# A change to a kernel

A Trainium2 kernel in raw Bass. Each change is traced through the code before it is run; then its result is given, and at the end why.

## The inputs

The reference program's inputs, by name, type and shape:

~~~text
x: float32 [8, 512, 512]
ctx_512: float32 [8, 64, 128]
L0_xattn_Wq: float32 [512, 512]
L0_xattn_Wkv_expand: float32 [1024, 128]
L0_xattn_Wout: float32 [512, 512]
L0_ffn_router_w: float32 [8, 512]
L0_ffn_wg: float32 [8, 512, 256]
L0_ffn_wu: float32 [8, 512, 256]
L0_ffn_wd: float32 [8, 256, 512]
L0_ffn_sg_w: float32 [512, 256]
L0_ffn_sg_b: float32 [256]
L0_ffn_su_w: float32 [512, 256]
L0_ffn_su_b: float32 [256]
L0_ffn_sd_w: float32 [256, 512]
L0_ffn_sd_b: float32 [512]
~~~

## The kernel

This version passes the check below. Parts that the changes do not touch are left out, as marked.

~~~python
import concourse.bass as bass
from concourse import mybir
from contextlib import ExitStack
F32 = mybir.dt.float32
F16 = mybir.dt.float16
I32 = mybir.dt.int32
U32 = mybir.dt.uint32
ALU = mybir.AluOpType
ACT = mybir.ActivationFunctionType
AX = mybir.AxisListType
P = 128
B, S, H = 8, 512, 512
NH, HD = 16, 32
SK, L = 64, 128
E, I = 8, 256
C = H // P
CI = I // P
# ... lines 18 to 37 left out
GU = C * 2 * I
WE = GU + CI * H
PIECE = 512
PIECES = WE // PIECE
EXPERT_PARTS = ((0, GU // 2), (GU // 2, GU // 2), (GU, WE - GU))
W_UP = 2.0 ** 14
X_UP = 2.0 ** 11
P_UP = 2.0 ** 14
KV_UP = 2.0 ** 6
Q_DOWN = 2.0 ** -20
XW = 1.0 / (X_UP * W_UP)
M_CTX, M_WK, M_WV, M_WQ, M_WO, M_R, M_GU, M_DOWN, M_BIAS = range(9)
N_MAG = 9
# ... lines 51 to 58 stand in the diff
    xn_dram = nc.dram_tensor("normed_tokens", [TOKENS, ROW], F32, kind="Internal").ap()
    xT_dram = nc.dram_tensor("normed_turned", [TOKENS, 2 * H], F16, kind="Internal").ap()
    mag_dram = nc.dram_tensor("magnitudes", [E * P * 3], F32, kind="Internal").ap()
    stack = ExitStack()
    with stack:
        def sb(name, shape, dt=F32):
            return stack.enter_context(nc.sbuf_tensor(name, shape, dt))
        def sem(name):
            return stack.enter_context(nc.semaphore(name))
        exp_all = sb("exp_all", [P, WE // 2 + E * WE])
        exp_raw = exp_all[:, WE // 2:]
        w_exp = exp_all[:, 0:E * WE].bitcast(F16).rearrange("p (e v w) -> p e v w", e=E, v=2)
        stage = exp_all[:, 4 * WE:]
        at = 0
        staged = []
        for n in (B * 2 * SK, 512, 512, C * H, C * H, WE, C * E):
            staged.append(stage[:, at:at + n])
            at += n
        ctx_sb, wk_sb, wv_sb, wq_raw, wo_raw, sh_raw, r_raw = staged
        ctx_sb = ctx_sb.rearrange("p (b d k) -> p b d k", b=B, d=2)
        w_sh = sb("w_sh", [P, 2, WE], F16)
        w_q = sb("w_q", [P, 2, C * H], F16)
        w_o = sb("w_o", [P, 2, C * H], F16)
        w_r = sb("w_r", [P, 2, C * E], F16)
        sizes = (C * B * SK, B * PAIRS * HD, C * HPC * SK, PAIRS * 2 * VW)
        kv_store = sb("kv_store", [P, sum(sizes)])[:, :]
        k_all, v_all, k_bd, v_bd = [kv_store[:, sum(sizes[:n]):sum(sizes[:n + 1])].bitcast(F16) for n in range(4)]
        k_all = k_all.rearrange("p (v c k) -> p v c k", v=2, c=C)
        v_all = v_all.rearrange("p (v b r d) -> p v b r d", v=2, b=B, r=PAIRS)
        k_bd = k_bd.rearrange("p (v c h k) -> p v c h k", v=2, c=C, h=HPC)
# ... lines 89 to 99 left out
        mag_diag = sb("mag_diag", [MAGS, 3, MAGS])
        ones_rows = sb("ones_rows", [MAGS, P])
        pow2 = sb("pow2", [P, N_MAG])
        inv2 = sb("inv2", [P, N_MAG])
        sc = sb("sc", [P, N_SC])
# ... lines 105 to 111 left out
        xn1T = sb("xn1T", [P, 2, C, P], F16)
        qT = sb("qT", [P, 2, C, P], F16)
# ... lines 114 to 116 left out
        attnT = sb("attnT", [P, 2, C, P], F16)
# ... lines 118 to 120 left out
        xn2T = sb("xn2T", [P, 2, C, P], F16)
# ... lines 122 to 127 left out
        piece = sb("piece", [P, PIECE])
# ... lines 129 to 171 left out
        xgT = [a.rearrange("p (v c q) -> p v c q", v=2, c=C) for a in (
# ... lines 173 to 185 left out
        waits_met = sem("waits_met")
        ctx_in, wq_in, wo_in, wsh_in, bias_in = [sem(n) for n in ("ctx_in", "wq_in", "wo_in", "wsh_in", "bias_in")]
        const_made, const_ready, kv_zeroed = sem("const_made"), sem("const_ready"), sem("kv_zeroed")
        mags_ready, mags_turned, diag_ready, mags_spread, maxima_read, scale_chain, scales_ready = [sem(n) for n in (
            "mags_ready", "mags_turned", "diag_ready", "mags_spread", "maxima_read", "scale_chain", "scales_ready")]
        wq_hi, wq_split, wo_split, wsh_split = [sem(n) for n in ("wq_hi", "wq_split", "wo_split", "wsh_split")]
        k_mm, k_hi, k_split, v_mm, v_hi, v_split, k_bd_ready, v_bd_ready = [sem(n) for n in (
            "k_mm", "k_hi", "k_split", "v_mm", "v_hi", "v_split", "k_bd_ready", "v_bd_ready")]
        expert_in, e_mags, e_mags_stored, e_mags_back, e_chain, e_scales_ready, piece_hi, piece_split = [
            sem(n) for n in ("expert_in", "e_mags", "e_mags_stored", "e_mags_back", "e_chain", "e_scales_ready",
                             "piece_hi", "piece_split")]
        xa_loaded = [sem(f"xa_loaded{i}") for i in range(2)]
        xr_loaded = [sem(f"xr_loaded{i}") for i in range(2)]
        ln_chain = [sem("ln1_chain"), sem("ln2_chain")]
        ln_var = [sem("ln1_var"), sem("ln2_var")]
        ln_eps = [sem("ln1_eps"), sem("ln2_eps")]
        ln_pow = [sem("ln1_pow"), sem("ln2_pow")]
        ln_rstd = [sem("ln1_rstd"), sem("ln2_rstd")]
        xn1_ready, xn1T_mm, xn1T_hi, xn1T_ready, q_mm, qT_hi, qT_ready = [sem(n) for n in (
            "xn1_ready", "xn1T_mm", "xn1T_hi", "xn1T_ready", "q_mm", "qT_hi", "qT_ready")]
        scores_mm, max_ready, shifted, probs_ready = [sem(n) for n in ("scores_mm", "max_ready", "shifted", "probs_ready")]
        probsT_mm, probsT_hi, probsT_ready, av_mm, recip_ready, attn_ready = [sem(n) for n in (
            "probsT_mm", "probsT_hi", "probsT_ready", "av_mm", "recip_ready", "attn_ready")]
        attnT_mm, attnT_hi, attnT_ready, proj_mm, x1_ready, x1b_ready = [sem(n) for n in (
            "attnT_mm", "attnT_hi", "attnT_ready", "proj_mm", "x1_ready", "x1b_ready")]
        xn2_ready, xn2_hi, xn2_parts, xn2_turned, xT_stored, router_mm, logits_ready, logits_stored, base_stored = [
            sem(n) for n in ("xn2_ready", "xn2_hi", "xn2_parts", "xn2_turned", "xT_stored", "router_mm",
# ... lines 213 to 219 stand in the diff
        gather_ready, add_ready, experts_ready, tables_ready = [sem(n) for n in (
            "gather_ready", "add_ready", "experts_ready", "tables_ready")]
        adds_ready, add_turn = sem("adds_ready"), sem("add_turn")
        y_added = [sem(f"y_added{i}") for i in range(2)]
        gathered = [sem(f"gathered{i}") for i in range(4)]
        shared_in = [sem(f"shared_in{i}") for i in range(4)]
        base_back = [sem(f"base_back{i}") for i in range(Y_RING)]
        y_stored = [sem(f"y_stored{i}") for i in range(Y_RING)]
        xg_mm, xgT_hi, xgT_ready, gate_mm, up_mm, silu_ready, hid_ready, hidT_hi, hidT_ready = [
            sem(n) for n in ("xg_mm", "xgT_hi", "xgT_ready", "gate_mm", "up_mm", "silu_ready", "hid_ready", "hidT_hi", "hidT_ready")]
        last_mm, last_hi, last_ready = sem("last_mm"), sem("last_hi"), sem("last_ready")
        parts_hi, parts_ready, hid_turned = sem("parts_hi"), sem("parts_ready"), [sem(f"hid_turned{i}") for i in range(4)]
        wo_scaled, wsh_scaled = sem("wo_scaled"), sem("wsh_scaled")
        hot_at_ready, hot_hi_ready = sem("hot_at_ready"), sem("hot_hi_ready")
        down_mm, y_w_made, y_w_ready, y_ready = [sem(n) for n in (
            "down_mm", "y_w_made", "y_w_ready", "y_ready")]
        def live(tile):
            return not isinstance(tile, int) or 0 <= tile < T
        def wait(eng, semaphore, value):
            if not isinstance(value, int) or value > 0:
# ... lines 240 to 255 left out
        def entry_amid(tile, entry):
            if isinstance(tile, int) and tile > T + 1:
# ... lines 258 to 262 left out
        def ranked(n):
            return n - T if T <= n < ENTRIES else None
        def found(e):
            return None if isinstance(e, int) and not 0 <= e < E else e
        def pieces_at(b, j):
            e = found(b - 3 if j == 0 else b - 2)
            return (None, ()) if e is None or j == 1 else (e, ((4, 5), None, (0, 1), (2, 3))[j])
        def raw_piece(e, k):
            return exp_raw[:, bass.ds(e * WE + k * PIECE, PIECE)]
        def split_piece(e, v, k):
# ... lines 273 to 279 stand in the diff
            blocks = ((b, a, 2),) if z == a + 1 else ((b, a, 1), (b + 1, z, 1))
            for h in range(2):
                rows = slice(SK * h, SK * h + SK)
                for first, at, k in blocks:
                    yield rows, v_all[rows, v, first:first + k, :, :], psum[rows, at:at + k, :].rearrange(
                        "p b (r h d) -> p b r h d", h=2, d=HD)[:, :, :, h, :]
        block = stack.enter_context(nc.Block())
        @block.sync
        def _(sp):
            def load_x(tile, j):
# ... lines 290 to 294 left out
            def load_expert(e, n):
                start, size = EXPERT_PARTS[n]
                wait(sp, expert_in, 16 * (3 * e + n))
                sp.dma_start(exp_raw[:, bass.ds(e * WE + start, size)],
# ... lines 299 to 308 left out
            def step(b, j):
                tile = TPB * b + j
                t3, t5, t6 = tile - 3, tile - 5, tile - 6
                if j == 0 and found(b - 2) is not None:
                    from_dram(b - 2)
                if live(tile + 1) and not (isinstance(b, int) and (b, j) == (0, 0)):
                    load_x(tile + 1, j + 1)
                if live(t3):
                    load_again(t3, j + 1)
# ... lines 318 to 325 left out
                if j == 2 and isinstance(b, int) and b == 2:
# ... lines 327 to 330 left out
                    sp.wait_ge(v_split, VALUE_PARTS)
# ... lines 332 to 382 left out
            sp.dma_start(r_raw, routerT).then_inc(wo_in, 16)
            sp.dma_start(wo_raw, woT).then_inc(wo_in, 16)
            sp.dma_start(sh_raw, shared).then_inc(wsh_in, 16)
# ... lines 386 to 426 left out
        def _(pool):
# ... lines 428 to 457 left out
            def low_piece(e, k):
                pool.wait_ge(piece_hi, 2 * (e * PIECES + k + 1))
                plain(pool)
                pool.tensor_tensor(split_piece(e, 1, k), piece[:, :], split_piece(e, 0, k),
                                   ALU.subtract).then_inc(piece_split, 1)
            def low_weights(dst, scaled, start, size, done):
                pool.tensor_tensor(dst[:, 1, start:start + size], scaled[:, start:start + size],
                                   dst[:, 0, start:start + size], ALU.subtract).then_inc(done, 1)
            def more_weights(tile):
# ... lines 467 to 474 stand in the diff
                    pool.wait_ge(wsh_scaled, 2)
                    low_weights(w_r, r_raw, 0, C * E, wsh_split)
                if tile in (7, 8, 9):
                    for k in range(2 * tile - 14, 2 * tile - 12):
                        pool.wait_ge(wsh_scaled, 2 * (k + 2))
                        low_weights(w_sh, sh_raw, k * PIECE, PIECE, wsh_split)
            def batch_keys(b):
                for h in range(HPC):
                    rows = slice(HD * h, HD * h + HD)
# ... lines 484 to 494 left out
            def step(b, j):
                tile = TPB * b + j
                t2, t3, t4, t5, t6 = [tile - n for n in range(2, 7)]
# ... lines 498 to 500 left out
                if isinstance(tile, int):
                    more_weights(tile)
                if j == 3 and live(t3) and not (isinstance(t3, int) and t3 == 0):
                    wait(pool, av_mm, t3)
                    if isinstance(t3, int):
                        pool.wait_ge(v_split, VALUE_PARTS)
                    pool.wait_ge(ln_rstd[0], tile + 1)
                    batch_values(b)
                if live(t5):
                    pool.wait_ge(xn2_hi, t5 + 1)
                    if j == 3:
                        wait(pool, v_bd_ready, 2 * (b + 1) if live(t3) else 0)
# ... lines 513 to 517 left out
                if j == 1 and live(t2 + 1):
                    wait(pool, scores_mm, t2 + 1)
                    if isinstance(b, int) and b == 0:
# ... lines 521 to 530 left out
                if live(t4):
# ... lines 532 to 534 left out
                    if isinstance(t4, int) and t4 == 0:
# ... lines 536 to 598 left out
        def _(act):
            def copy(dst, src, scale, done):
                act.activation(dst, src, ACT.Copy, scale=scale).then_inc(done, 1)
            def high_values(n):
                act.wait_ge(v_mm, n + 1)
                for rows, dst, src in value_parts(0, n):
                    copy(dst, src, sc[rows, S_V:S_V + 1], v_hi)
            def row_sums(col, src):
                act.activation(hidT[:, :, :, :, :].rearrange("p n v c q -> p (n v c q)")[:, 0:src.shape[-1]], src, ACT.Abs,
                               accum_out=mags[:, col:col + 1]).then_inc(sums_ready, 1)
            def first_weights():
                act.wait_ge(wo_in, 32)
# ... lines 611 to 621 stand in the diff
                here = slice(start, start + size)
# ... lines 623 to 638 stand in the diff
            def expert_sums(e, n):
                act.wait_ge(expert_in, 16 * (3 * e + n + 1))
                wait(act, e_mags, 3 * e + n)
                if n == 0:
                    wait(act, e_mags_stored, 16 * e)
                start, size = EXPERT_PARTS[n]
                plain(act)
                act.activation(sums_out, exp_raw[:, bass.ds(e * WE + start, size)], (ACT.Square, ACT.Square, ACT.Abs)[n],
                               accum_out=emag[:, n:n + 1]).then_inc(e_mags, 1)
            def high_piece(e, k):
                which = 0 if k < GU // PIECE else 1
                esc_now = esc[:, bass.ds(e, 1), which]
                act.wait_ge(e_scales_ready, e + 1)
                wait(act, piece_split, e * PIECES + k)
                plain(act)
                copy(split_piece(e, 0, k), raw_piece(e, k), esc_now, piece_hi)
                copy(piece[:, :], raw_piece(e, k), esc_now, piece_hi)
            def step(b, j):
                tile = TPB * b + j
                t1, t2, t3, t4, t5, t6 = [tile - n for n in range(1, 7)]
                e, pieces = pieces_at(b, j)
# ... lines 660 to 665 stand in the diff
                if live(t3):
                    for n in range(2):
                        act.wait_ge(probsT_mm, 2 * t3 + n + 1)
                        copy(probsT_flat[:, 4 * P * n:4 * P * n + 4 * P], bank(n), P_UP, probsT_hi)
                if live(t1) and not (isinstance(t1, int) and t1 == 0):
                    turn_first(t1)
                if live(t5):
                    act.wait_ge(ln_rstd[1], t5 + 1)
                    wait(act, xn2_stored[(j + 1) % 2], 16 * (TPB // 2 * b + (j - 5) // 2))
                    act.activation(xn2[:, (j + 1) % 2, 0:H], x1, ACT.Identity, bias=rstd[:, 1, 2:3],
                                   scale=rstd[:, 1, 1:2]).then_inc(xn2_ready, 1)
                if live(t5):
                    act.wait_ge(xn2_ready, t5 + 1)
                    wait(act, xn2_turned, 16 * t5)
                    copy(xn2p[:, 0, :], xn2[:, (j + 1) % 2, 0:H], 1.0, xn2_hi)
                if isinstance(t2, int) and t2 == 0:
                    high_values(1)
                if live(tile):
# ... lines 684 to 691 stand in the diff
                    act.wait_ge(router_mm, t6 + 1)
                    wait(act, logits_ready, t6 - 1)
                    copy(logit_terms[:, j % 2, :], psum[:, 6, 0:2 * E], sc[:, S_R:S_R + 1], terms_ready)
                if pieces:
                    high_piece(e, pieces[0])
                entry_amid(tile, entry)
                measured = found(b - 1)
                if measured is not None and j == 1:
                    expert_sums(measured, 0)
                    expert_sums(measured, 1)
                if live(t2):
# ... lines 703 to 709 stand in the diff
                    high_piece(e, pieces[1])
                if isinstance(b, int) and (b, j) == (0, 0):
                    turn_first(0)
                    first_weights()
            def hot_tokens(quad):
                act.wait_ge(hot_at_ready, quad + 1)
                for i in range(4):
                    tok = 4 * quad + i
                    copy(hot_hi[quad % 2][:, :, i, :], hot_hi[quad % 2][:, :, i, :], token_no[:, tok:tok + 1], hot_hi_ready)
            def entry(n):
# ... lines 720 to 733 left out
                if elive(m):
                    wait(act, hid_ready, m)
                    if tm is None:
                        act.wait_ge(gate_mm, m + 1)
                        for o in range(CI):
                            ins = act.activation(silu_g[:, o * P:(o + 1) * P], psum[:, GATE_BANK[m % 2], o * P:(o + 1) * P],
                                                 ACT.Silu, bias=sh_bias[:, o:o + 1], scale=sc[:, S_GU:S_GU + 1])
# ... lines 741 to 743 left out
                        copy(flat(hidT[:, m % 4, 0, :, :]), hid[:, :], sc[:, S_HID:S_HID + 1], hidT_hi)
# ... lines 745 to 756 left out
        def _(dve):
            links = [0]
            def link(ins):
                links[0] += 1
                ins.then_inc(scale_chain, 1)
                dve.wait_ge(scale_chain, links[0])
            def magnitude(col, src):
                dve.tensor_reduce(mags[:, col:col + 1], src, AX.X, ALU.max, apply_absolute_value=True).then_inc(mags_ready, 1)
            def largest(group):
                a, z = GROUPS[group - 1]
                n = z - a
                dve.wait_ge(mags_turned, group)
                link(dve.tensor_reduce(mag_max[0:n, group - 1:group], psum[0:n, MAG_BANK[group - 1], 0:P], AX.X, ALU.max))
                dve.tensor_scalar(mag_diag[0:n, group - 1, 0:n], ident[0:n, 0:n], mag_max[0:n, group - 1:group], None,
                                  ALU.mult).then_inc(diag_ready, 1)
            def spread_maxima(group):
                a, z = GROUPS[group - 1]
                dve.wait_ge(mags_spread, group)
                dve.tensor_scalar(maxima[:, a:z], psum[:, MAG_BANK[group - 1], P:P + z - a], TINY, None, ALU.max
                                  ).then_inc(maxima_read, 1)
            def powers(group):
                a, z = GROUPS[group - 1]
                dve.wait_ge(maxima_read, group)
                link(dve.tensor_scalar(pow2[:, a:z].bitcast(I32), maxima[:, a:z].bitcast(I32), 0x7F800000, None,
                                       ALU.bitwise_and))
                link(dve.tensor_scalar(inv2[:, a:z].bitcast(I32), pow2[:, a:z].bitcast(I32), -1.0, float(0x7F000000),
                                       ALU.mult, ALU.add))
            def col(table, n):
                return table[:, n:n + 1]
            def low(dst, src, scale, high, done):
                dve.scalar_tensor_tensor(dst, src, scale, high, ALU.mult, ALU.subtract).then_inc(done, 1)
            def first_weights():
                dve.wait_ge(wq_in, 16)
                magnitude(M_WQ, wq_raw)
                turn_first(0)
                dve.wait_ge(ctx_in, 64)
                magnitude(M_CTX, staged[0])
                magnitude(M_WK, wk_sb)
                magnitude(M_WV, wv_sb)
# ... lines 796 to 802 stand in the diff
                link(dve.tensor_scalar(col(sc, S_EXP), col(pow2, M_WK), col(pow2, M_CTX), SCALE * XW / (Q_DOWN * KV_UP),
                                       ALU.mult, ALU.mult))
                link(dve.tensor_scalar(col(sc, S_EXP), col(sc, S_EXP), col(pow2, M_WQ), None, ALU.mult))
            def late_scales():
                spread_maxima(2)
                powers(2)
                link(dve.tensor_scalar(col(sc, S_X1), col(pow2, M_WV), col(pow2, M_CTX), 1.0 / (KV_UP * W_UP),
                                       ALU.mult, ALU.mult))
                link(dve.tensor_scalar(col(sc, S_X1), col(sc, S_X1), col(pow2, M_WO), None, ALU.mult))
                link(dve.tensor_scalar(col(sc, S_R), col(pow2, M_R), XW, None, ALU.mult))
                dve.tensor_scalar(inv2[:, M_WO:M_GU], inv2[:, M_WO:M_GU], W_UP, None, ALU.mult).then_inc(scales_ready, 1)
            def low_values(n):
                for i, ((rows, dst, src), (_, high, _)) in enumerate(zip(value_parts(1, n), value_parts(0, n))):
                    dve.wait_ge(v_hi, VALUE_PAIRS[n][2] + i + 1)
                    low(dst, src, sc[rows, S_V:S_V + 1], high, v_split)
            def first_splits():
                for half in range(2):
                    here = slice(half * C * H // 2, (half + 1) * C * H // 2)
                    dve.wait_ge(wq_hi, half + 1)
                    low(w_q[:, 1, here], wq_raw[:, here], col(sc, S_TMP), w_q[:, 0, here], wq_split)
                largest(2)
                dve.wait_ge(k_hi, 1)
# ... lines 825 to 831 stand in the diff
            def second_magnitudes():
# ... lines 833 to 839 stand in the diff
                powers(3)
                link(dve.tensor_scalar(col(sc, S_GU), col(pow2, M_GU), XW, None, ALU.mult))
                link(dve.tensor_scalar(col(sc, S_TMP2), col(pow2, M_BIAS), 2.0, None, ALU.mult))
                link(dve.scalar_tensor_tensor(col(sc, S_TMP2), col(pow2, M_GU), 2.0 ** 10, col(sc, S_TMP2),
                                              ALU.mult, ALU.add))
                g, inv_g = col(sc, S_BASE), col(sc, S_HID)
                link(dve.tensor_scalar(g.bitcast(I32), col(sc, S_TMP2).bitcast(I32), 0x7F800000, None, ALU.bitwise_and))
                link(dve.tensor_scalar(inv_g.bitcast(I32), g.bitcast(I32), -1.0, float(0x7F000000), ALU.mult, ALU.add))
                link(dve.tensor_scalar(inv_g, inv_g, inv_g, 2.0 ** 13, ALU.mult, ALU.mult))
                link(dve.tensor_scalar(inv_g, inv_g, col(sc, S_GU), None, ALU.mult))
                link(dve.tensor_scalar(sh_bias[:, CI:2 * CI], sh_bias[:, CI:2 * CI], col(inv2, M_GU), X_UP * W_UP,
                                       ALU.mult, ALU.mult))
                link(dve.tensor_scalar(g, g, g, 2.0 ** -13 / W_UP, ALU.mult, ALU.mult))
                link(dve.tensor_scalar(g, g, col(pow2, M_DOWN), None, ALU.mult))
                dve.tensor_scalar(inv2[:, M_GU:N_MAG], inv2[:, M_GU:N_MAG], W_UP, None, ALU.mult).then_inc(scales_ready, 1)
# ... lines 855 to 861 left out
            def expert_scales(e, n):
# ... lines 863 to 884 left out
                if n == 6:
                    dve.tensor_scalar(esc[:, bass.ds(e, 1), :].rearrange("p o n -> p (o n)"), i2, W_UP, None, ALU.mult
                                      ).then_inc(e_scales_ready, 1)
            def step(b, j):
                tile = TPB * b + j
                t1, t2, t3, t4 = [tile - n for n in range(1, 5)]
                e = found(b - 1)
                scaled = found(b - 2) if j == 1 else None
                begun = found(b - 2) if j == 0 else None
                if live(tile):
                    dve.wait_ge(xa_loaded[j % 2], 16 * (TPB // 2 * b + j // 2 + 1))
                    stage_stats(0, x_in[:, j % 2, 0:H], tile)
                if live(tile):
                    join_stats(0, tile)
# ... lines 899 to 904 stand in the diff
                                      ALU.subtract).then_inc(attnT_ready, 1)
                if live(t3):
                    for n in range(2):
                        dve.wait_ge(probsT_hi, 2 * t3 + n + 1)
                        low(probsT_flat[:, 8 * P + 4 * P * n:8 * P + 4 * P * n + 4 * P], bank(n), P_UP,
                            probsT_flat[:, 4 * P * n:4 * P * n + 4 * P], probsT_ready)
                if scaled is not None:
                    expert_scales(scaled, 2)
# ... lines 913 to 919 stand in the diff
                if live(t2):
                    dve.wait_ge(scores_mm, t2 + 1)
                    wait(dve, probsT_mm, 2 * t2)
                    scores = bank(2, 2).rearrange("p (h k) -> p h k", k=SK)
                    dve.tensor_reduce(head_max[:, :], scores, AX.X, ALU.max).then_inc(max_ready, 1)
                if scaled is not None:
                    expert_scales(scaled, 4)
                if live(t2):
                    dve.wait_ge(max_ready, t2 + 1)
                    dve.tensor_tensor(probs[:, :, :], scores, head_max[:, :, None].to_broadcast([P, NH, SK]),
                                      ALU.subtract).then_inc(shifted, 1)
                if isinstance(b, int) and (b, j) == (1, 1):
# ... lines 932 to 938 stand in the diff
                    dve.wait_ge(proj_mm, t4 + 1)
                    dve.wait_ge(xr_loaded[j % 2], 16 * (TPB // 2 * b + j // 2 - 1))
                    wait(dve, x1b_ready, t4)
                    wait(dve, xn2_ready, t4)
                    dve.scalar_tensor_tensor(x1, bank(4), col(sc, S_X1), x_in[:, 2 + j % 2, 0:H], ALU.mult,
                                             ALU.add).then_inc(x1_ready, 1)
                    dve.wait_ge(x1_ready, t4 + 1)
                    stage_stats(1, x1, t4)
                if begun is not None:
# ... lines 948 to 950 left out
                if live(t3):
                    dve.wait_ge(av_mm, t3 + 1)
# ... lines 953 to 956 left out
                if live(t3):
                    dve.wait_ge(recip_ready, t3 + 1)
                    wait(dve, attnT_mm, t3)
                    dve.tensor_tensor(attn[:, :, :].rearrange("p (n q) d -> p n q d", n=2), av[:, :, :, 0:HD],
                                      recip[:, :].rearrange("p (n q) -> p n q", n=2)[:, :, :, None].to_broadcast(
                                          [P, 2, NH // 2, HD]), ALU.mult).then_inc(attn_ready, 1)
                if scaled is not None:
                    expert_scales(scaled, 6)
                if isinstance(b, int) and (b, j) == (0, 0):
                    first_weights()
# ... lines 967 to 973 stand in the diff
                if isinstance(b, int) and (b, j) == (1, 1):
                    second_scales()
            route_links = [0]
            def then(ins):
                route_links[0] += 1
                ins.then_inc(route_chain, 1)
                dve.wait_ge(route_chain, route_links[0])
            def by_te(a):
                return a.rearrange("p (t e) -> p t e", **te)
# ... lines 983 to 990 left out
            within, first, lo, hi = [picked[:, n, :, :] for n in (1, 2, 3, 4)]
            exp_f = small[:, 4 * T:4 * T + SLOTS]
            one_expert = y_scale_at
            def pick(values, oneh):
                then(dve.tensor_reduce(best, values, AX.X, ALU.max))
                then(dve.tensor_tensor(by_te(eq), values, over_e(best), ALU.is_equal))
# ... lines 997 to 1024 left out
            def route_places(k, oneh):
# ... lines 1026 to 1028 left out
                then(dve.tensor_reduce(first[:, k, :], by_te(selected), AX.X, ALU.add))
            def route_digits():
# ... lines 1031 to 1035 left out
                then(dve.tensor_tensor(hi, hi, first, ALU.add))
# ... lines 1037 to 1060 left out
            def route_experts():
# ... lines 1062 to 1068 left out
                then(dve.scalar_tensor_tensor(e_scales[:, 2, :], p_gu, 2.0 ** 3 / W_UP, p_gu, ALU.mult, ALU.mult))
# ... lines 1070 to 1111 left out
            def entry(n):
# ... lines 1113 to 1136 left out
                if elive(m):
                    dve.wait_ge(silu_ready, m + 1)
                    dve.wait_ge(up_mm, m + 1)
                    if tm is None:
                        wait(dve, hidT_ready, m)
                        up = psum[:, UP_BANK[m % 2], 0:I]
                        for o in range(CI):
                            here = slice(o * P, (o + 1) * P)
                            ins = dve.scalar_tensor_tensor(hid[:, here], up[:, here], sh_bias[:, CI + o:CI + o + 1],
# ... lines 1146 to 1149 left out
                        low(flat(hidT[:, m % 4, 1, :, :]), hid[:, :], col(sc, S_HID), flat(hidT[:, m % 4, 0, :, :]), hidT_ready)
# ... lines 1151 to 1157 left out
                if kd is not None:
                    k, tk = kd, ranked(kd)
                    dve.wait_ge(down_mm, k + 1)
                    if tk is None:
                        dve.wait_ge(base_back[k % Y_RING], 16 * (k // Y_RING + 1))
                        dve.scalar_tensor_tensor(y[:, k % Y_RING, :], bank(DOWN_BANK[k % 2]), col(sc, S_BASE),
# ... lines 1164 to 1174 left out
        def _(pe):
# ... lines 1176 to 1180 left out
            def product(dst, lhsT, rhs, n, done=None):
                for c in range(n):
                    for a, z in PASSES:
                        last = pe.matmul(dst, lhsT(a, c), rhs(z, c), start=(c == 0 and a == z == 0),
                                         stop=(c == n - 1 and a == 1))
                if done is not None:
                    last.then_inc(done, 1)
            def chunks(t4):
                return lambda v, c: t4[:, v, c, :]
            def columns(w, width, first=0):
# ... lines 1191 to 1200 stand in the diff
                n = z - a
                pe.wait_ge(diag_ready, group)
                pe.matmul(psum[:, MAG_BANK[group - 1], P:P + n], ones_rows[0:n, :], mag_diag[0:n, group - 1, 0:n],
                          start=True, stop=True).then_inc(mags_spread, 1)
            def values(n):
                for i in range(2):
                    last = pe.matmul(bank(value_banks(n)[i]), ctx_sb[:, 2 * VALUE_PAIRS[n][0] + i, :, :].rearrange(
                        "p d k -> p (d k)"), wv_sb, start=True, stop=True)
                last.then_inc(v_mm, 1)
# ... lines 1210 to 1216 stand in the diff
                                     ctx_sb[:, :, 0, :], start=True, stop=True)
                last.then_inc(k_mm, 1)
                turn_magnitudes(2)
                pe.wait_ge(scales_ready, 1)
                values(0)
            def turn_first(tile):
                if isinstance(tile, int) and tile == 1:
                    pe.wait_ge(v_split, 2)
                pe.wait_ge(xn1_ready, tile + 1)
                wait(pe, xn1T_ready, tile)
                transposes(bank(7), xn1[:, :], C, xn1T_mm)
            pe.wait_ge(const_ready, 4)
            def turned(dst, xT, weights, n, done):
                for o in range(n):
                    for c in range(C):
                        for a, z in PASSES:
                            last = pe.matmul(dst[:, o * P:(o + 1) * P], weights(a, c, o), xT[:, z, c, :],
                                             start=(c == 0 and a == z == 0), stop=(c == C - 1 and a == 1))
                last.then_inc(done, 1)
            def step(b, j):
                tile = TPB * b + j
                t1, t2, t3, t4, t5, t6 = [tile - n for n in range(1, 7)]
                if live(t2):
                    pe.wait_ge(xn1T_ready, t2 + 1)
                    wait(pe, qT_ready, t2)
                    if isinstance(b, int) and (b, j) == (1, 2):
                        pe.wait_ge(maxima_read, 3)
                    if isinstance(t2, int) and t2 == 0:
                        pe.wait_ge(wq_split, 2)
# ... lines 1246 to 1274 stand in the diff
                    for c in range(C):
                        dst = psum[:, 2 + c // 2, (c % 2) * 2 * P:(c % 2) * 2 * P + 2 * P]
                        for a, z in PASSES:
                            last = pe.matmul(dst, qT[:, a, c, :], k_bd[:, z, c, :, :].rearrange("p h k -> p (h k)"),
                                             start=(a == z == 0 and (j != 2 or c % 2 == 0)), stop=(a == 1 and j != 2))
                        if j == 2 and c % 2 == 1:
# ... lines 1281 to 1289 stand in the diff
                    pe.wait_ge(xn2_turned, 16 * (t6 + 1))
                    wait(pe, terms_ready, t6)
                    if isinstance(t6, int) and t6 == 0:
                        pe.wait_ge(wsh_split, 1)
                    both_parts = w_r[:, :, :].rearrange("p v (c e) -> p c v e", c=C)
                    for c in range(C):
                        for a in ((0, 1), (1, 0))[c == C - 1]:
                            if a == 0:
                                last = pe.matmul(psum[:, 6, 0:2 * E].rearrange("p (v e) -> p v e", v=2), xn2T[:, 0, c, :],
                                                 both_parts[:, c, :, :], start=(c == 0), stop=(c == C - 1))
                            else:
                                last = pe.matmul(psum[:, 6, 0:E], xn2T[:, 1, c, :], w_r[:, 0, c * E:(c + 1) * E],
                                                 start=False, stop=False)
                    last.then_inc(router_mm, 1)
                if live(t4):
                    pe.wait_ge(attnT_ready, t4 + 1)
                    if isinstance(t4, int) and t4 == 0:
                        pe.wait_ge(wo_split, 4)
                    product(bank(4), chunks(attnT), columns(w_o, H), C, proj_mm)
                if isinstance(b, int) and (b, j) == (1, 1):
                    spread_magnitudes(3)
                if live(t3):
                    pe.wait_ge(probsT_ready, 2 * (t3 + 1))
# ... lines 1313 to 1320 left out
                if isinstance(b, int) and (b, j) == (0, 0):
# ... lines 1322 to 1342 left out
            def expert_part(e, v, first, size):
                return w_exp[:, bass.ds(e, 1), v, first:first + size].rearrange("p o w -> p (o w)")
            def entry(n):
# ... lines 1346 to 1351 left out
                if t is not None:
                    pe.wait_ge(gathered[t % 4], 16 * (t // 4 + 1))
                    wait(pe, xgT_ready, t - 1)
                    transposes(bank(XG_BANK[t % 2]), x_in[:, t % 4, :], C, xg_mm)
                if elive(m):
# ... lines 1357 to 1365 left out
                    else:
                        pe.wait_ge(xgT_ready, tm + 1)
                        e = expert_now[tm % 4]
                        product(bank(GU_BANK[m % 2]), chunks(xgT[m % 4]),
                                lambda v, c: expert_part(e, v, c * 2 * I, 2 * I), C, up_mm)
# ... lines 1371 to 1375 left out
                if k is not None:
# ... lines 1377 to 1386 left out
                    if tk is None:
                        product(bank(DOWN_BANK[k % 2]), chunks(hidT[:, k % 4]), columns(w_sh, H, GU), CI, down_mm)
                    else:
                        e = expert_now[tk % 4]
                        product(bank(DOWN_BANK[k % 2]), chunks(hidT[:, tk % 4]),
                                lambda v, c: expert_part(e, v, GU + c * H, H), CI, down_mm)
# ... lines 1393 to 1430 left out
~~~

## The check

Each version is built for the chip and then run in the instruction-level simulator with its race detector on. The run must end, and the outputs must be finite and agree with the reference within bounds. A version can fail by a data race, a semaphore race, a deadlock, NaN or inf, wrong values, a read of memory that it has not written, or a refusal by the build. The simulator fills memory that was never written with NaN and refuses most reads of bytes that still belong to an earlier tile. The race detector takes semaphore waits and drains, with what follows from them, as order. Queue order serves between TensorE's matmuls and transposes, except in the row-tile case below; on another engine it does not order a compute instruction's write after an earlier compute instruction's read, whatever the distance. It also counts as data races, when nothing orders them, two engines on one PSUM bank and 32-partition quadrant, reads included; two matmuls from different row tiles of one tiling mode into one bank and quadrant; and two Pool instructions in which different Q7 cores both read or both write the same 16 partitions, the cores being counted from each operand's start partition. A wait on an engine's compute instruction covers its earlier compute instructions. Most reads of SBUF or PSUM bytes last written under another tensor's name are refused, padding included.

## Change 1, to the kernel above

~~~diff
--- before.py
+++ after.py
@@ -51,8 +51,8 @@
 GROUPS = ((M_CTX, M_WO), (M_WO, M_GU), (M_GU, N_MAG))
 MAGS = M_WO
 MAG_BANK = (6, 4, 5)
-VALUE_PAIRS = ((0, 6, 0), (3, 2, 2), (1, 4, 4), (2, 4, 8))
-VALUE_PARTS = 12
+VALUE_PAIRS = ((0, 6, 0), (3, 0, 2), (1, 2, 4), (2, 2, 6))
+VALUE_PARTS = 8
 (S_K, S_V, S_EXP, S_X1, S_GU, S_HID, S_BASE, S_R, S_TMP, S_TMP2) = range(10)
 N_SC = 10
 def xattn_moe(nc, x, ctxT, wqT, wkT, wvT, woT, routerT, experts, shared, sh_b, sd_b, out):
@@ -213,7 +213,7 @@
                              "logits_ready", "logits_stored", "base_stored")]
         xn2_stored = [sem(f"xn2_stored{i}") for i in range(2)]
         terms_ready = sem("terms_ready")
-        sums_ready = sem("sums_ready")
+        sums_ready, wq_scale_ready = sem("sums_ready"), sem("wq_scale_ready")
         route_const, route_chain, both_ready, rank_mm = [sem(n) for n in (
             "route_const", "route_chain", "both_ready", "rank_mm")]
         hot_ready, hot_used = sem("hot_ready"), sem("hot_used")
@@ -273,7 +273,7 @@
             return w_exp[:, bass.ds(e, 1), v, k * PIECE:(k + 1) * PIECE].rearrange("p o w -> p (o w)")
         def value_banks(n):
             first = VALUE_PAIRS[n][1]
-            return (first, 6 if first == 4 else first + 1)
+            return (first, first + 1)
         def value_parts(v, n):
             a, z = value_banks(n)
             b = 2 * VALUE_PAIRS[n][0]
@@ -467,8 +467,8 @@
                 if tile == 2:
                     pool.wait_ge(v_split, 2)
                     batch_values(0)
-                if tile in (2, 3):
-                    for k in range(2 * tile - 4, 2 * tile - 2):
+                if tile == 3:
+                    for k in range(4):
                         pool.wait_ge(wo_scaled, 2 * (k + 1))
                         low_weights(w_o, wo_raw, k * PIECE, PIECE, wo_split)
                 if tile == 4:
@@ -611,11 +611,12 @@
                 row_sums(M_WO, wo_raw)
                 act.wait_ge(sums_ready, 1)
                 row_sums(M_R, r_raw)
-                act.wait_ge(scales_ready, 1)
+                act.wait_ge(wq_scale_ready, 1)
                 for half in range(2):
                     here = slice(half * C * H // 2, (half + 1) * C * H // 2)
                     copy(w_q[:, 0, here], wq_raw[:, here], sc[:, S_TMP:S_TMP + 1], wq_hi)
                 act.wait_ge(k_mm, 1)
+                act.wait_ge(scales_ready, 1)
                 copy(k_all[:, 0, :, :].rearrange("p c k -> p (c k)"), bank(0, 4), sc[:, S_K:S_K + 1], k_hi)
                 high_values(0)
             def weight_piece(dst, raw, start, size, which, done):
@@ -623,16 +624,18 @@
                 copy(dst[:, 0, here], raw[:, here], inv2[:, which:which + 1], done)
                 copy(raw[:, here], raw[:, here], inv2[:, which:which + 1], done)
             def more_weights(tile):
-                if tile in (2, 3):
+                if tile == 3:
                     act.wait_ge(scales_ready, 2)
-                    for k in (2 * tile - 4, 2 * tile - 3):
+                    for k in range(2):
                         weight_piece(w_o, wo_raw, k * PIECE, PIECE, M_WO, wo_scaled)
-                if tile == 3:
-                    weight_piece(w_r, r_raw, 0, C * E, M_R, wsh_scaled)
                 if tile in (6, 7, 8):
                     act.wait_ge(scales_ready, 3)
                     for k in (2 * tile - 12, 2 * tile - 11):
                         weight_piece(w_sh, sh_raw, k * PIECE, PIECE, M_GU if k < GU // PIECE else M_DOWN, wsh_scaled)
+            def last_weights():
+                for k in range(2, 4):
+                    weight_piece(w_o, wo_raw, k * PIECE, PIECE, M_WO, wo_scaled)
+                weight_piece(w_r, r_raw, 0, C * E, M_R, wsh_scaled)
             def turn_first(tile):
                 act.wait_ge(xn1T_mm, tile + 1)
                 copy(flat(xn1T[:, 0, :, :]), bank(7), X_UP, xn1T_hi)
@@ -660,6 +663,8 @@
                 if live(t2):
                     act.wait_ge(q_mm, t2 + 1)
                     copy(flat(qT[:, 0, :, :]), bank(5), Q_DOWN, qT_hi)
+                if isinstance(t2, int) and t2 in (1, 2):
+                    high_values(t2 + 1)
                 if live(t4):
                     act.wait_ge(attnT_mm, t4 + 1)
                     copy(flat(attnT[:, 0, :, :]), bank(4), 1.0, attnT_hi)
@@ -684,8 +689,6 @@
                     act.wait_ge(ln_rstd[0], tile + 1)
                     act.activation(xn1[:, :], x_in[:, j % 2, 0:H], ACT.Identity, bias=rstd[:, 0, 2:3],
                                    scale=rstd[:, 0, 1:2]).then_inc(xn1_ready, 1)
-                if isinstance(t2, int) and t2 == 0:
-                    high_values(2)
                 if isinstance(tile, int):
                     more_weights(tile)
                 if live(t6):
@@ -703,7 +706,10 @@
                     act.wait_ge(shifted, t2 + 1)
                     act.activation(probs[:, :, :], probs[:, :, :], ACT.Exp, scale=sc[:, S_EXP:S_EXP + 1]).then_inc(probs_ready, 1)
                 if isinstance(t3, int) and t3 == 0:
-                    high_values(3)
+                    last_weights()
+                if isinstance(tile, int) and tile == 4:
+                    act.wait_ge(wsh_in, 16)
+                    row_sums(M_DOWN, sh_raw[:, GU:WE])
                 if measured is not None and j == 2:
                     expert_sums(measured, 2)
                 if len(pieces) > 1:
@@ -796,7 +802,8 @@
                 largest(1)
                 spread_maxima(1)
                 powers(1)
-                link(dve.tensor_scalar(col(sc, S_TMP), col(inv2, M_WQ), W_UP, None, ALU.mult))
+                dve.tensor_scalar(col(sc, S_TMP), col(inv2, M_WQ), W_UP, None, ALU.mult).then_inc(wq_scale_ready, 1)
+                dve.wait_ge(wq_scale_ready, 1)
                 link(dve.tensor_scalar(col(sc, S_K), col(inv2, M_WK), col(inv2, M_CTX), KV_UP, ALU.mult, ALU.mult))
                 dve.tensor_scalar(col(sc, S_V), col(inv2, M_WV), col(inv2, M_CTX), KV_UP, ALU.mult, ALU.mult
                                   ).then_inc(scales_ready, 1)
@@ -825,7 +832,6 @@
                 low(k_all[:, 1, :, :].rearrange("p c k -> p (c k)"), bank(0, 4), col(sc, S_K),
                     k_all[:, 0, :, :].rearrange("p c k -> p (c k)"), k_split)
                 low_values(0)
-                late_scales()
             def turn_first(tile):
                 dve.wait_ge(xn1T_hi, tile + 1)
                 low(flat(xn1T[:, 1, :, :]), bank(7), X_UP, flat(xn1T[:, 0, :, :]), xn1T_ready)
@@ -833,7 +839,6 @@
                 dve.wait_ge(wsh_in, 16)
                 magnitude(M_GU, sh_raw[:, 0:GU])
             def third_magnitudes():
-                magnitude(M_DOWN, sh_raw[:, GU:WE])
                 dve.wait_ge(bias_in, 32)
                 magnitude(M_BIAS, sh_bias[:, :])
             def second_scales():
@@ -899,6 +904,8 @@
                 if live(t2):
                     dve.wait_ge(qT_hi, t2 + 1)
                     low(flat(qT[:, 1, :, :]), bank(5), Q_DOWN, flat(qT[:, 0, :, :]), qT_ready)
+                if isinstance(t2, int) and t2 in (1, 2):
+                    low_values(t2 + 1)
                 if live(t4):
                     dve.wait_ge(attnT_hi, t4 + 1)
                     dve.tensor_tensor(flat(attnT[:, 1, :, :]), bank(4), flat(attnT[:, 0, :, :]),
@@ -913,7 +920,7 @@
                 if live(t1) and not (isinstance(t1, int) and t1 == 0):
                     turn_first(t1)
                 if isinstance(t2, int) and t2 == 0:
-                    low_values(1)
+                    late_scales()
                 if scaled is not None:
                     expert_scales(scaled, 3)
                 entry_amid(tile, entry)
@@ -932,7 +939,7 @@
                     largest(3)
                     spread_maxima(3)
                 if isinstance(t2, int) and t2 == 0:
-                    low_values(2)
+                    low_values(1)
                 if begun is not None:
                     expert_scales(begun, 0)
                 if live(t4):
@@ -967,7 +974,6 @@
                 if isinstance(b, int) and (b, j) == (0, 1):
                     first_splits()
                 if isinstance(b, int) and (b, j) == (0, 3):
-                    low_values(3)
                     second_magnitudes()
                 if isinstance(b, int) and (b, j) == (1, 0):
                     third_magnitudes()
@@ -1191,10 +1197,10 @@
                 return lambda v, c: w[:, v, first + c * width:first + (c + 1) * width]
             def turn_magnitudes(group):
                 a, z = GROUPS[group - 1]
-                if group == 2:
-                    pe.wait_ge(sums_ready, 2)
-                else:
-                    pe.wait_ge(mags_ready, z if group == 1 else z - 2)
+                if group > 1:
+                    pe.wait_ge(sums_ready, group)
+                if group != 2:
+                    pe.wait_ge(mags_ready, z if group == 1 else z - 3)
                 pe.transpose(psum[0:z - a, MAG_BANK[group - 1], 0:P], mags[:, a:z], ident[:, :]).then_inc(mags_turned, 1)
             def spread_magnitudes(group):
                 a, z = GROUPS[group - 1]
@@ -1210,7 +1216,7 @@
             def first_products():
                 pe.wait_ge(ctx_in, 4 * 16)
                 for c in range(C):
-                    if c == C // 2:
+                    if c == 1:
                         turn_magnitudes(1)
                         spread_magnitudes(1)
                     last = pe.matmul(psum[:, c, :].rearrange("p (b k) -> p b k", b=B), wk_sb[:, c * P:(c + 1) * P],
@@ -1246,29 +1252,32 @@
                     turned(bank(5), xn1T, lambda v, c, o: w_q[:, v, c * H + o * P:c * H + (o + 1) * P], C, q_mm)
                 if isinstance(t2, int) and t2 == 0:
                     spread_magnitudes(2)
+                if isinstance(t2, int) and t2 in (1, 2):
+                    pe.wait_ge(shifted, t2)
+                    values(t2 + 1)
                 if live(t4):
                     pe.wait_ge(attn_ready, t4 + 1)
                     wait(pe, x1_ready, t4)
                     if isinstance(t4, int) and t4 == 0:
-                        pe.wait_ge(v_split, VALUE_PARTS)
+                        pe.wait_ge(maxima_read, 2)
                     transposes(bank(4), attn_flat, C, attnT_mm)
                 if live(t3):
                     pe.wait_ge(probs_ready, t3 + 1)
                     wait(pe, attn_ready, t3)
+                    if isinstance(t3, int) and t3 == 0:
+                        pe.wait_ge(v_split, 4)
                     for n in range(2):
                         transposes(bank(n), probs_flat[:, 4 * P * n:4 * P * n + 4 * P], PAIRS // 2, probsT_mm)
                 if live(t1) and not (isinstance(t1, int) and t1 == 0):
                     turn_first(t1)
                 if isinstance(t2, int) and t2 == 0:
                     pe.wait_ge(k_split, 1)
-                    pe.wait_ge(maxima_read, 2)
                     values(1)
-                    values(2)
                 entry_amid(tile, entry)
                 if live(t2):
                     pe.wait_ge(qT_ready, t2 + 1)
-                    if isinstance(t2, int) and t2 == 0:
-                        pe.wait_ge(v_split, 4)
+                    if isinstance(t2, int) and t2 in (1, 2):
+                        pe.wait_ge(v_split, 4 + 2 * t2)
                     wait(pe, shifted, t2)
                     if j == 2:
                         pe.wait_ge(k_bd_ready, HPC * (b + 1))
@@ -1281,9 +1290,6 @@
                             last = pe.matmul(bank(2 + c // 2).rearrange("p (h k) -> p h k", k=SK), ident16[:, :],
                                              too_late[:, None, :].to_broadcast([P, 2 * HPC, SK]), start=False, stop=True)
                     last.then_inc(scores_mm, 1)
-                if isinstance(b, int) and (b, j) == (0, 3):
-                    pe.wait_ge(v_split, 8)
-                    values(3)
                 if isinstance(b, int) and (b, j) == (1, 1):
                     turn_magnitudes(3)
                 if live(t6):
~~~

### Trace

1. The diff in order.
 - `VALUE_PAIRS` becomes (0,6,0), (3,0,2), (1,2,4), (2,2,6). `VALUE_PARTS` is 8.
 - New semaphore `wq_scale_ready`.
 - `value_banks` returns (first, first + 1).
 - Pool splits all four `w_o` pieces at tile 3.
 - ACT `first_weights` waits `wq_scale_ready` before the `w_q` copies and `scales_ready` after `k_mm`.
 - ACT scales `w_o` pieces 0, 1 in `more_weights(3)`; pieces 2, 3 and `w_r` go to `last_weights`, late in tile 3.
 - ACT `high_values(2)` and `(3)` follow the `qT` copy at tiles 3 and 4. `row_sums(M_DOWN)` is added at tile 4.
 - DVE: `S_TMP` increments `wq_scale_ready`; `late_scales` moves to tile 2; `low_values(1)` moves later in tile 2; `(2)` and `(3)` go to tiles 3 and 4; `magnitude(M_DOWN)` goes.
 - PE: new waits in `turn_magnitudes`; group 1 turns at c == 1; `values(1)` at tile 2, `(2)` and `(3)` at tiles 3 and 4; bank guards are rewritten.

2. Value counts. Each pair now has adjacent banks, so `value_parts` takes the `((b, a, 2),)` block and yields one part per half: 2 parts, 4 x 2 = 8. Offsets are 0, 2, 4, 6. PE, ACT and DVE all run n = 0, 1, 2, 3 in that order, so `v_mm`, `v_hi` and `v_split` are consistent; `low_values(1)` waits `v_hi` 3 and 4. While DVE reads rows 0..63, ACT may read rows 64..127 of the same bank: other quadrants, which the Trainium skill says do not collide.

3. Banks 0, 1: `values(1)` at tile 2 overwrites the key products. PE waits `k_split` 1 just before, and that DVE instruction waited `k_hi`, so both readers are finished. The next printed writer is the probs transpose at t3 == 0, behind `pe.wait_ge(v_split, 4)`. `v_split` 4 comes from DVE tile 2, itself after `v_hi` 4. Ordered.

4. Banks 2, 3. Is removing the `v_split` 4 wait before the scores of tile 0 harmful? No value product has used these banks by then, and `k_split` 1 frees the keys. At tile 3, `values(2)` waits `shifted` 1: DVE increments it after its last read of the scores of tile 0, and `max_ready` was waited before. Scores of tile 1 then wait `v_split` 4 + 2 = 6. At tile 4: `shifted` 2, `values(3)`, then `v_split` 8. The exponential reads `probs` in SBUF, not the bank.

5. Bank 4: group 2 turns into it, `largest(2)` reads, the spread writes after `diag_ready`, and `spread_maxima(2)` reads. No value product touches it now, which explains the dropped `maxima_read` 2 before `values(1)`. The transposes of attention at tile 4 wait `maxima_read` 2. Bank 6: `values(0)` waits `scales_ready` 1, after the reads of group 1. Bank 7: PE `turn_first(1)` waits `v_split` 2. Both close there.

6. Deadlock at tiles 0 and 1. PE: c = 0, then `turn_magnitudes(1)` needs `mags_ready` 4 and `sums_ready` is skipped since group is 1. DVE supplies all four before `largest(1)`. After the remaining key products, `turn_magnitudes(2)` needs `sums_ready` 2, which ACT issues before `wq_scale_ready` is awaited. `mags_ready` is skipped for group 2. From `largest(1)` on, DVE proceeds to `scales_ready` 1 without needing ACT. ACT then gets `k_mm`. `first_splits` needs `wq_hi`, `mags_turned` 2, `k_hi`, `v_hi` 2: all supplied.

7. Tile 2. PE: q of tile 0, spread(2) with `diag_ready` 2 from DVE tile 1, `turn_first(1)`, `values(1)`, scores. ACT: `qT_hi`, `turn_first(1)`, `high_values(1)`, exponential. DVE: `qT` low, `turn_first(1)`, `late_scales`, maximum, shift, `low_values(1)`. Each wait points backward along these chains; scores need no `v_split`, so `low_values(1)` after the shift makes no cycle.

8. Tiles 3 and 4. PE waits `shifted` 1 from DVE tile 2, then `values(2)`. ACT's copy follows `qT_hi`, DVE's low follows `qT` low, PE goes on to probs. `values(3)` repeats this with `shifted` 2. No engine waits on a later item of its own peer.

9. Output weights. ACT at tile 3 waits `scales_ready` 2 (DVE tile 2). Pool waits `wo_scaled` 2, 4, 6, 8, the last two from `last_weights`. Could ACT be waiting for Pool work behind that? The printed Pool work after `more_weights` at tile 3 is skipped: `batch_values` excludes t3 == 0, and t4, t5 are not live. `v_bd` for batch 0 came at tile 2. Lines 498 to 500, ahead of `more_weights`, are left out. PE wants `wo_split` 4 at tile 4, which matches four pieces. `w_r` gives `wsh_scaled` 2 at tile 3, before Pool's wait at tile 4 and before the `2 * (k + 2)` counts.

10. Scales. `S_TMP` increments `wq_scale_ready` and DVE waits on it itself, so order on DVE stays; `scale_chain` counts from the Python counter and loses one link evenly. `S_K` and `S_V` are read after `scales_ready` 1. `S_EXP` comes before `shifted` 1 on DVE, and that wait covers it.

11. `row_sums(M_DOWN)`. `sh_raw` is loaded: `act.wait_ge(wsh_in, 16)`. The scratch is `hidT[..., 0:1024]`, smaller than the `M_WO` use of 2048. Is the write over the earlier sums ordered? ACT has waited `scales_ready` 2, which follows PE's `sums_ready` 2. Group 3 waits `sums_ready` 3 and `mags_ready` 9 - 3 = 6: four first magnitudes, `M_GU`, `M_BIAS`. PE runs it at tile 5, after ACT tile 4. The in-place scaling of `sh_raw` waits `scales_ready` 3, which follows the reading. Column 7 of `mags` has one writer.

12. `expert_sums` at tile 5 writes `sums_out`, whose definition is left out. If it shared bytes with `hidT`, no printed ACT wait on `sums_ready` 3 would stand between the two writes. That is not shown either way.

13. Values. A row sum of 1024 absolute values exceeds the maximum by some 2^8. Scaled weights fall near 2^14 / 2^10 = 16; the fp16 residual near 2^-7 stays well above its smallest step. `S_BASE` multiplies by the same `pow2` of `M_DOWN`, so the scale cancels; `M_WO` already uses a sum of 2048. Abs, by the Trainium skill, sits in every activation set.

14. SP waits `v_split`, `VALUE_PARTS` at tile 10; 8 is reached at tile 4. Pool's same wait at tile 7 is met too.

15. Weighing: no printed line fails. The riskiest access is `values(2)` in banks 2, 3 amid live scores, closed by `shifted` t2 before and `v_split` 4 + 2 * t2 after. The remaining doubt is the unseen `sums_out` and hidden uses of changed counts. The forecast is a pass.

Verdict before the run: it passes the check (chance of passing: 82 in 100).

### Result

The version passed the check.

## Why change 1 passed

A near version read memory that it had not written, or went out of bounds:

~~~text
RuntimeError: Attempt to read data for sbuf tensor mag_diag (id: 21) accessed memory that's uninitialized
~~~

From that version to this one:

~~~diff
--- before.py
+++ after.py
@@ -921,5 +921,4 @@
                     turn_first(t1)
                 if isinstance(t2, int) and t2 == 0:
-                    largest(2)
                     late_scales()
                 if scaled is not None:
~~~

The near version broke the count of `diag_ready`. The code makes it positional: each `largest(group)` ends in `.then_inc(diag_ready, 1)`, and `spread_magnitudes(group)` does `pe.wait_ge(diag_ready, group)`. So each group must be measured exactly once, in order.

The change moves `late_scales()` out of `first_splits` into the tile 2 block, while `largest(2)` stays in `first_splits`. The counts run 1, 2, 3, and the third increment is the write of `mag_diag[0:n, 2, 0:n]`.

The near version called `largest(2)` again just before `late_scales()`. Its `mags_turned` wait was already met, so it raised `diag_ready` to 3 at tile 2. At tile 5 the third spread on PE then found its wait met. `largest(3)` still had to wait for the third `mags_turned`, so its slice of `mag_diag` could be unwritten when the matmul read it. The message says that `mag_diag` was read uninitialized; it does not name the instruction, so the third spread is the likely reader.

Removing that one call makes 3 mean "group 3 written" again. The moved value products in banks 2 and 3 hold through `shifted` before `values(2)` and `values(3)`, and `v_split` 6 and 8 before the following scores.

The trace in hindsight. Steps 3 to 5 decided the bank moves, and steps 6 to 8 the order across engines. The trace came close to the near version's fault without testing it: step 5 has the spread follow `diag_ready` and step 7 takes "`diag_ready` 2 from DVE tile 1", but no step counts the calls of `largest` up to the third wait. That count is 1, 2, 3 here.

Step 9 left three unseen Pool lines open, step 12 the definition of `sums_out`, and step 13 guessed the size of the row sum. The pass settles these for the simulator's check and its inputs; a chip was not run.

To carry over. When a change splits a helper and moves part of it, recount every increment of a semaphore whose waits use a group number: a duplicate call in an early group meets a later group's wait before its data is written.
